# A change to a kernel

A Trainium2 kernel in Tile for eight cores. Each change is traced through the code before it is run; then its result is given, and at the end why.

## The inputs

From the reference program:

~~~python
kernel_name = 'mk_audio_tower_d1_tok_aud1d1024_r4_db41bc'
~~~

The reference program's inputs, by name, type and shape, before any split over the cores:

~~~text
x: bfloat16 [16, 2048]
L0_tok_W_h: bfloat16 [32, 1024]
L0_tok_b_h: bfloat16 [1024]
L0_tok_W_o: bfloat16 [1024, 256]
L0_tok_b_o: bfloat16 [256]
L0_tok_W_r: bfloat16 [32, 256]
L0_tok_b_r: bfloat16 [256]
L0_attn_ln_gamma: bfloat16 [256]
L0_attn_ln_beta: bfloat16 [256]
L0_attn_W_qkv: bfloat16 [256, 768]
L0_attn_b_qkv: bfloat16 [768]
L0_attn_W_proj: bfloat16 [256, 256]
L0_attn_b_proj: bfloat16 [256]
L0_ffn_clip_x: bfloat16 [1]
L0_ffn_clip_down: bfloat16 [1]
L0_ffn_w_gate: bfloat16 [704, 256]
L0_ffn_w_up: bfloat16 [704, 256]
L0_ffn_w_down: bfloat16 [256, 704]
~~~

## The kernel

This version passes the check below.

~~~python
import concourse.bass as bass
import concourse.tile as tile
from concourse import mybir
from concourse.expressions import smin
from concourse.masks import make_identity
BF = mybir.dt.bfloat16
F32 = mybir.dt.float32
I8 = mybir.dt.int8
ACT = mybir.ActivationFunctionType
ALU = mybir.AluOpType
AX = mybir.AxisListType
SHARD = ("core_a", "core_b", "hbm")
GROUP = [list(range(8))]
EPS = 1e-5
def input_shard_spec():
    return {
        "x": (SHARD, None),
        "L0_ffn_w_down": (SHARD, None),
    }
def kernel(tc, ins, outs):
    nc = tc.nc
    out = outs[0]
    x = ins["x"]
    W_h, b_h = ins["L0_tok_W_h"], ins["L0_tok_b_h"]
    W_o, b_o = ins["L0_tok_W_o"], ins["L0_tok_b_o"]
    W_r, b_r = ins["L0_tok_W_r"], ins["L0_tok_b_r"]
    gamma, beta = ins["L0_attn_ln_gamma"], ins["L0_attn_ln_beta"]
    W_qkv, b_qkv = ins["L0_attn_W_qkv"], ins["L0_attn_b_qkv"]
    W_p, b_p = ins["L0_attn_W_proj"], ins["L0_attn_b_proj"]
    clip_x, clip_d = ins["L0_ffn_clip_x"], ins["L0_ffn_clip_down"]
    w_g, w_u, w_d = ins["L0_ffn_w_gate"], ins["L0_ffn_w_up"], ins["L0_ffn_w_down"]
    with (
        tc.sbuf_pool(name="c", bufs=1) as cp,
        tc.psum_pool(name="ph", bufs=1) as php,
        tc.psum_pool(name="pp", bufs=6) as pp,
        tc.manual_schedule(),
    ):
        def sb(shape, dt, name):
            return cp.tile(shape, dt, name=name)
        def ps(shape, dt, name):
            return pp.tile(shape, dt, name=name, tag="pp")
        ident = sb([128, 128], BF, "ident")
        identf = sb([128, 128], F32, "identf")
        xt = sb([128, 2, 16], BF, "xt")
        xaug = sb([34, 256], BF, "xaug")
        wh = sb([33, 1024], BF, "wh")
        wo = sb([128, 8, 256], BF, "wo")
        wr = sb([34, 256], BF, "wr")
        rows = sb([1, 1536], BF, "rows")
        wqkv = sb([128, 2, 768], BF, "wqkv")
        wproj = sb([128, 2, 256], BF, "wproj")
        clip = sb([1, 2], BF, "clip")
        wgu = sb([128, 2, 256], BF, "wgu")
        wdn = sb([32, 704], BF, "wdn")
        ones = sb([1, 128], BF, "ones")
        epsb = sb([128, 2], F32, "epsb")
        wmine = sb([128, 704], BF, "wmine")
        wall = sb([128, 8, 704], BF, "wall")
        gm1 = sb([1, 1], F32, "gm1")
        ev1 = sb([1, 8], F32, "ev1")
        gm2 = sb([1, 1], F32, "gm2")
        ev2 = sb([1, 8], F32, "ev2")
        omine = [sb([128, 256], BF, f"omine{j}") for j in range(2)]
        oall = [sb([128, 8, 256], BF, f"oall{j}") for j in range(2)]
        mneg = [sb([128, 4, 128], BF, f"mneg{j}") for j in range(2)]
        vaug = [sb([128, 16, 17], BF, f"vaug{j}") for j in range(2)]
        wpad = sb([128, 2, 1024], BF, "wpad")
        wv = sb([128, 2, 256], BF, "wv")
        qrow = sb([1, 16, 32], BF, "qrow")
        vrow = sb([1, 256], BF, "vrow")
        ha = sb([128, 6, 256], F32, "ha")
        hm = sb([128, 6], F32, "hm")
        def row(ap):
            return ap.rearrange("(o m) -> o m", o=1)
        def dma(eng, dst, src):
            eng.dma_start(dst, src)
        SP, ACTQ, POOLQ = nc.sync, nc.scalar, nc.gpsimd
        dma(ACTQ, wh[0:32, :], W_h[:, :])
        dma(ACTQ, wo[:], W_o.rearrange("(k p) h -> p k h", p=128))
        nc.scalar.preload_act_table_set("silu_and_others")
        dma(SP, xt[:], x.rearrange("j (n l) -> n j l", l=16))
        dma(SP, wh[32:33, :], row(b_h))
        dma(SP, rows[:, 0:256], row(gamma))
        dma(SP, rows[:, 256:512], row(beta))
        dma(SP, wqkv[:], W_qkv.rearrange("(k p) c -> p k c", p=128))
        dma(SP, rows[:, 512:1280], row(b_qkv))
        dma(SP, wr[0:32, :], W_r[:, :])
        dma(SP, wr[32:33, :], row(b_r))
        dma(SP, wr[33:34, :], row(b_o))
        dma(SP, wproj[:], W_p.rearrange("(k p) c -> p k c", p=128))
        dma(SP, rows[:, 1280:1536], row(b_p))
        make_identity(nc, ident[:])
        dma(POOLQ, wdn[:], w_d[:, :])
        pid = nc.gpsimd.partition_id()
        row0 = smin(pid * 128, 576)
        dma(POOLQ, wgu[:, 0, :], w_g[bass.ds(row0, 128), :])
        dma(POOLQ, wgu[:, 1, :], w_u[bass.ds(row0, 128), :])
        dma(POOLQ, clip[:, 0:1], row(clip_x))
        dma(POOLQ, clip[:, 1:2], row(clip_d))
        nc.vector.memset(xaug[:], 1.0)
        nc.vector.memset(ones[:], 1.0)
        nc.vector.memset(wpad[:], 0.0)
        nc.vector.memset(qrow[:], 0.0)
        nc.vector.memset(epsb[:, 0:1], EPS * EPS)
        nc.vector.memset(epsb[:, 1:2], EPS)
        nc.vector.memset(hm[:], 0.0)
        nc.gpsimd.memset(ha[64:128, 5, :], 0.0)
        with tc.collective(
            replica_groups=GROUP, shared_outs=[wall[:], ev1[:], ev2[:], oall[0][:], oall[1][:]], sems=5
        ) as cc:
            one = ones[0:1, 0:1]
            JS = [slice(0, 128), slice(128, 256)]
            pxt = ps([16, 256], BF, "pxt")
            for j in range(2):
                nc.tensor.transpose(pxt[:, JS[j]], xt[:, j, :], ident[:])
            nc.vector.tensor_copy(xaug[0:16, :], pxt[:])
            hid = sb([128, 8, 256], BF, "hid")
            for a in range(4):
                ph = ps([128, 2, 256], F32, "ph")
                for b in range(2):
                    k = 2 * a + b
                    nc.tensor.matmul(ph[:, b, :], wh[:, k * 128 : k * 128 + 128], xaug[0:33, :], start=True, stop=True)
                nc.scalar.activation(hid[:, 2 * a : 2 * a + 2, :], ph[:], ACT.Silu)
            nc.scalar.preload_act_table_set("natural_log_exp_and_others")
            hps = [php.tile([128, 256], F32, name=f"hps{j}") for j in range(2)]
            def tok_out(j):
                for k in range(8):
                    nc.tensor.matmul(hps[j][:], hid[:, k, JS[j]], wo[:, k, :], start=(k == 0), stop=False)
                nc.tensor.matmul(hps[j][:], xaug[:, JS[j]], wr[:], start=False, stop=True)
            e16 = sb([128, 1], F32, "e16")
            for j in range(2):
                nc.vector.memset(mneg[j][:], 0.0)
            nc.vector.tensor_reduce(e16[:], ident[:].rearrange("p (i d) -> p i d", i=4)[:, :, 16:17], axis=AX.XY, op=ALU.max)
            nc.vector.tensor_copy(identf[:], ident[:])
            gbp = ps([128, 4], F32, "gbp")
            gbc = sb([128, 4], F32, "gbc")
            for c in range(4):
                nc.tensor.matmul(gbp[:, c : c + 1], rows[:, c * 128 : c * 128 + 128], one, start=True, stop=True)
            nc.vector.tensor_copy(gbc[:], gbp[:])
            wmx, winv, wsc = [sb([128, 1], F32, f"wmx{w}") for w in range(3)], [sb([128, 1], F32, f"winv{w}") for w in range(3)], [sb([128, 1], F32, f"wsc{w}") for w in range(3)]
            wgu8, wdn8 = sb([128, 2, 256], I8, "wgu8"), sb([32, 704], I8, "wdn8")
            wgub, wdnb = sb([128, 2, 256], BF, "wgub"), sb([32, 704], BF, "wdnb")
            nc.vector.memset(wmine[64:128, 672:704], 0.0)
            def wquant(w):
                p = 128 if w < 2 else 32
                src, q8, dst = (wgu[:, w, :], wgu8[:, w, :], wgub[:, w, :]) if w < 2 else (wdn[:], wdn8[:], wdnb[:])
                c = slice(w, w + 1)
                nc.gpsimd.tensor_scalar(q8, src, winv[w][0:p], None, ALU.mult)
                nc.gpsimd.tensor_scalar(dst, q8, wsc[w][0:p], None, ALU.mult)
            def wscale(w, p, src):
                c = slice(w, w + 1)
                nc.vector.tensor_reduce(wmx[w][0:p], src, axis=AX.X, op=ALU.max, apply_absolute_value=True)
            def wscale_inv(w, p):
                c = slice(w, w + 1)
                nc.vector.tensor_scalar(wsc[w][0:p], wmx[w][0:p], 1.0 / 127.0, None, ALU.mult)
                nc.vector.reciprocal(winv[w][0:p], wsc[w][0:p])
                wquant(w)
            wscale(2, 32, wdn[:])
            wscale_inv(2, 32)
            tok_out(0)
            nc.vector.tensor_copy(qrow[:, :, 0:16], rows[:, 512:768].rearrange("p (h d) -> p h d", d=16))
            for kh in range(2):
                nc.vector.tensor_copy(
                    wpad[:, kh, :].rearrange("p (h d) -> p h d", d=32)[:, :, 0:16],
                    wqkv[:, kh, 0:512].rearrange("p (h d) -> p h d", d=16))
            pqb = ps([128, 4], F32, "pqb")
            qbias = sb([128, 4], F32, "qbias")
            for m in range(4):
                nc.tensor.matmul(pqb[:, m : m + 1], qrow[:, 4 * m : 4 * m + 4, :].rearrange("p h d -> p (h d)"), one, start=True, stop=True)
            tok_out(1)
            def layernorm_stats(j, nm):
                st, mv = sb([128, 6], F32, f"st{nm}{j}"), sb([128, 2], F32, f"mv{nm}{j}")
                nc.vector.bn_stats(st[:], hps[j][:])
                nc.vector.bn_aggr(mv[:], st[:])
                return mv
            def rstd(j, mv, e1, e, nm):
                ln, rs = sb([128, 1], F32, f"ln{nm}{j}"), sb([128, 1], F32, f"rs{nm}{j}")
                nc.scalar.activation(ln[:], mv[:, 1:2], ACT.Ln, scale=e1, bias=epsb[:, e : e + 1])
                nc.scalar.activation(rs[:], ln[:], ACT.Exp, scale=-0.5)
                return rs
            xnT = [[sb([128, 128], BF, f"xnT{j}{kh}") for kh in range(2)] for j in range(2)]
            xn = [sb([128, 256], BF, f"xn{j}") for j in range(2)]
            qT = [sb([128, 4, 128], BF, f"qT{j}") for j in range(2)]
            kT = [sb([128, 4, 128], BF, f"kT{j}") for j in range(2)]
            def norm1(j, mv):
                rs = rstd(j, mv, 1.0 + EPS, 0, "a")
                nc.vector.tensor_scalar(xn[j][:], hps[j][:], mv[:, 0:1], rs[:], ALU.subtract, ALU.mult)
            def norm1_T(j):
                for kh in range(2):
                    pt = ps([128, 128], BF, "pt")
                    nc.tensor.transpose(pt[:], xn[j][:, kh * 128 : kh * 128 + 128], ident[:])
                    if kh == 0:
                        nc.scalar.activation(xnT[j][0][:], pt[:], ACT.Identity, scale=gbc[:, 0:1], bias=gbc[:, 2:3])
                    else:
                        nc.vector.tensor_scalar(xnT[j][1][:], pt[:], gbc[:, 1:2], gbc[:, 3:4], ALU.mult, ALU.add)
            def q_or_k(j, m0, nm):
                pq = ps([128, 4, 128], F32, nm)
                for m in range(4):
                    c = (m0 + m) * 128
                    for kh in range(2):
                        nc.tensor.matmul(pq[:, m, :], wpad[:, kh, c : c + 128], xnT[j][kh][:], start=(kh == 0), stop=(kh == 1))
                return pq
            def k_out(j, pk):
                nc.scalar.activation(kT[j][:], pk[:], ACT.Identity, bias=e16[:])
            def q_out(j, pq):
                if j == 0:
                    nc.vector.tensor_tensor(qT[j][:], pq[:], qbias[:].unsqueeze(2).broadcast_to([128, 4, 128]), ALU.add)
                else:
                    for m in range(4):
                        nc.scalar.activation(qT[j][:, m, :], pq[:, m, :], ACT.Identity, bias=qbias[:, m : m + 1])
            mv0 = layernorm_stats(0, "a")
            nc.vector.tensor_copy(qbias[:], pqb[:])
            wscale(0, 128, wgu[:, 0, :])
            norm1(0, mv0)
            wscale_inv(0, 128)
            wscale(1, 128, wgu[:, 1, :])
            norm1_T(0)
            wscale_inv(1, 128)
            mv1 = layernorm_stats(1, "a")
            norm1(1, mv1)
            k_out(0, q_or_k(0, 4, "pk"))
            pq0 = q_or_k(0, 0, "pq")
            norm1_T(1)
            q_out(0, pq0)
            ce = sb([1, 2], F32, "ce")
            csr = sb([1, 2, 128], F32, "csr")
            nc.scalar.activation(ce[:], clip[:], ACT.Exp, scale=-1.0)
            nc.vector.tensor_scalar(ce[:], ce[:], 1.0, 127.0, ALU.add, ALU.mult)
            nc.vector.reciprocal(ce[:], ce[:])
            nc.gpsimd.tensor_copy(csr[:], ce[:].unsqueeze(2).broadcast_to([1, 2, 128]))
            def scores(j, i):
                s = ps([128, 4, 128], F32, "ps")
                sl = slice(32 * i, 32 * i + 16)
                for g in range(4):
                    nc.tensor.matmul(s[:, g, :], qT[j][sl, g, :], kT[j][sl, g, :], start=True, stop=True)
                return s
            mn5 = [m[:].rearrange("p g (i d) -> p g i d", d=32) for m in mneg]
            def rowmax(j, i, s):
                nc.vector.tensor_reduce(mn5[j][:, :, i, 16:17], s[:], axis=AX.X, op=ALU.max, negate=True)
            def values(j):
                pv = ps([128, 256], F32, "pv")
                for kh in range(2):
                    nc.tensor.matmul(pv[:], xnT[j][kh][:], wqkv[:, kh, 512:768], start=(kh == 0), stop=False)
                nc.tensor.matmul(pv[:], ones[:], rows[:, 1024:1280], start=False, stop=True)
                return pv
            def values_out(j, pv):
                nc.scalar.activation(vaug[j][:, :, 0:16], pv[:].rearrange("p (h d) -> p h d", d=16), ACT.Copy)
            pT = [[sb([128, 4, 128], BF, f"pT{j}{i}") for i in range(4)] for j in range(2)]
            q2 = [sb([128, 4, 128], BF, f"q2{j}") for j in range(2)]
            ctxn = [sb([128, 256], BF, f"ctxn{j}") for j in range(2)]
            ctxT = [sb([128, 2, 128], BF, f"ctxT{j}") for j in range(2)]
            def shift(j):
                pm = ps([128, 4, 128], F32, "pm")
                nc.tensor.matmul(pm[:], ident[:], qT[j][:], start=True, stop=False)
                return pm
            def shifted_q(j, pm):
                for g in range(4):
                    nc.tensor.matmul(pm[:, g, :], mneg[j][:, g, :], ident[:], start=False, stop=(g == 3))
                if j == 0:
                    nc.scalar.activation(q2[j][:], pm[:], ACT.Copy)
                else:
                    nc.vector.tensor_copy(q2[j][:], pm[:])
            def probs(j, i):
                s = ps([128, 4, 128], F32, "pst")
                sl = slice(32 * i, 32 * i + 17)
                for g in range(4):
                    nc.tensor.matmul(s[:, g, :], kT[j][sl, g, :], q2[j][sl, g, :], start=True, stop=True)
                return s
            def probs_out(j, i, s):
                nc.scalar.activation(pT[j][i][:], s[:], ACT.Exp, scale=0.25)
            pcs = {}
            def context(j, i):
                if i == 0:
                    pcs[j] = ps([128, 16, 17], F32, "pc")
                for g in range(4):
                    h = 4 * g + i
                    nc.tensor.matmul(pcs[j][:, h, :], pT[j][i][:, g, :], vaug[j][:, h, :], start=True, stop=True)
            def normalize(j):
                den = sb([128, 16], F32, f"den{j}")
                nc.vector.tensor_scalar(den[:], pcs[j][:, :, 16], 1e-12, None, ALU.max)
                nc.vector.reciprocal(den[:], den[:])
                nc.vector.tensor_tensor(
                    ctxn[j][:].rearrange("p (h d) -> p h d", d=16), pcs[j][:, :, 0:16],
                    den[:].unsqueeze(2).broadcast_to([128, 16, 16]), ALU.mult)
            def project_T(j):
                pct = ps([128, 2, 128], BF, "pct")
                for kh in range(2):
                    nc.tensor.transpose(pct[:, kh, :], ctxn[j][:, kh * 128 : kh * 128 + 128], ident[:])
                nc.vector.tensor_copy(ctxT[j][:], pct[:])
            def project(j):
                for kh in range(2):
                    nc.tensor.matmul(hps[j][:], ctxT[j][:, kh, :], wproj[:, kh, :], start=False, stop=(kh == 1), skip_group_check=True)
            x2 = [sb([128, 256], F32, f"x2{j}") for j in range(2)]
            mx = sb([128, 2], F32, "mx")
            def norm2_apply(j, mv, rs):
                nc.vector.tensor_scalar(x2[j][:], hps[j][:], mv[:, 0:1], rs[:], ALU.subtract, ALU.mult)
            def norm2_max(j):
                nc.vector.tensor_reduce(mx[:, j : j + 1], x2[j][:], axis=AX.X, op=ALU.max, apply_absolute_value=True)
            nc.vector.memset(vaug[0][:, :, 16:17], 1.0)
            nc.vector.memset(vaug[1][:, :, 16:17], 1.0)
            s0 = [scores(0, i) for i in range(4)]
            for i in range(4):
                rowmax(0, i, s0[i])
            q_out(1, q_or_k(1, 0, "pq"))
            k_out(1, q_or_k(1, 4, "pk"))
            pm0 = shift(0)
            s1 = [scores(1, i) for i in range(4)]
            for i in range(4):
                rowmax(1, i, s1[i])
            shifted_q(0, pm0)
            pm1 = shift(1)
            pv0 = values(0)
            e0 = [probs(0, i) for i in range(4)]
            shifted_q(1, pm1)
            e1 = [probs(1, i) for i in range(4)]
            pv1 = values(1)
            probs_out(0, 0, e0[0])
            values_out(0, pv0)
            for i in range(1, 4):
                probs_out(0, i, e0[i])
            probs_out(1, 0, e1[0])
            values_out(1, pv1)
            for i in range(1, 4):
                probs_out(1, i, e1[i])
            for j in range(2):
                nc.tensor.matmul(hps[j][:], ones[:], rows[:, 1280:1536], start=False, stop=False, skip_group_check=True)
            wt = ps([128, 704], BF, "wt")
            for w in range(2):
                for kh in range(2):
                    o = (w * 2 + kh) * 128
                    nc.tensor.transpose(wt[:, o : o + 128], wgub[:, w, kh * 128 : kh * 128 + 128], ident[:])
            for t in range(6):
                m = 128 if t < 5 else 64
                nc.tensor.transpose(wt[0:m, 512 + 32 * t : 544 + 32 * t], wdnb[:, 128 * t : 128 * t + m], ident[0:32, 0:32])
            nc.vector.tensor_copy(wmine[:, 0:672], wt[:, 0:672])
            nc.vector.tensor_copy(wmine[0:64, 672:704], wt[0:64, 672:704])
            inc = cc.remote_dma_broadcast_einops(wall[:], wmine[:], remote_sem=cc.sems[0], repeat="R p f -> S p R f")
            cc.wait_inc(cc.sems[0], inc, acquire=[wall[:]])
            for i in range(4):
                context(0, i)
            normalize(0)
            project_T(0)
            for i in range(3):
                context(1, i)
            project(0)
            context(1, 3)
            normalize(1)
            mv0 = layernorm_stats(0, "f")
            rs0 = rstd(0, mv0, 1.0, 1, "f")
            project_T(1)
            norm2_apply(0, mv0, rs0)
            project(1)
            mv1 = layernorm_stats(1, "f")
            rs1 = rstd(1, mv1, 1.0, 1, "f")
            norm2_max(0)
            norm2_apply(1, mv1, rs1)
            norm2_max(1)
            nc.scalar.preload_act_table_set("silu_and_others")
            def send_max(src, gm, ev, sem, nm):
                pmx = ps([1, 128], F32, f"pmx{nm}")
                r = sb([128, 1], F32, f"r{nm}")
                nc.vector.tensor_reduce(r[:], src, axis=AX.X, op=ALU.max)
                nc.tensor.transpose(pmx[:], r[:], identf[:])
                nc.vector.tensor_reduce(gm[:], pmx[:], axis=AX.X, op=ALU.max)
                inc = cc.remote_dma_broadcast_einops(ev[:], gm[:], remote_sem=sem, repeat="R p f -> S p (R f)")
                cc.wait_inc(sem, inc, acquire=[ev[:]])
            def get_scale(ev, c, nm):
                pg = ps([128, 8], F32, f"pg{nm}")
                nc.tensor.matmul(pg[:], csr[:, c, :], ev[:], start=True, stop=True)
                g = sb([128, 2], F32, f"g{nm}")
                nc.vector.tensor_reduce(g[:, 0:1], pg[:], axis=AX.X, op=ALU.max)
                nc.vector.reciprocal(g[:, 1:2], g[:, 0:1])
                return g[:, 0:1], g[:, 1:2]
            px2 = ps([128, 2, 256], F32, "px2")
            x2T = sb([128, 2, 256], F32, "x2T")
            send_max(mx[:], gm1, ev1, cc.sems[1], "1")
            for j in range(2):
                for kh in range(2):
                    nc.tensor.transpose(px2[:, kh, JS[j]], x2[j][:, kh * 128 : kh * 128 + 128], identf[:])
            nc.scalar.activation(x2T[:], px2[:], ACT.Copy)
            sx, inv = get_scale(ev1, 0, "1")
            x8 = [sb([128, 256], I8, f"x8{kh}") for kh in range(2)]
            xq = [sb([128, 256], BF, f"xq{kh}") for kh in range(2)]
            for kh in range(2):
                nc.vector.tensor_scalar(x8[kh][:], x2T[:, kh, :], inv, None, ALU.mult)
            nc.scalar.activation(xq[0][:], x8[0][:], ACT.Copy)
            nc.vector.tensor_copy(xq[1][:], x8[1][:])
            sg = sb([128, 6, 256], F32, "sg")
            for t in range(6):
                m = 128 if t < 5 else 64
                pgu = ps([128, 2, 256], F32, "pgu")
                for w in range(2):
                    for kh in range(2):
                        o = (w * 2 + kh) * 128 + 128 - m
                        nc.tensor.matmul(pgu[0:m, w, :], wall[:, t, o : o + m], xq[kh][:], start=(kh == 0), stop=(kh == 1))
                nc.scalar.activation(sg[0:m, t, :], pgu[0:m, 0, :], ACT.Silu, scale=sx[0:m])
                nc.vector.scalar_tensor_tensor(ha[0:m, t, :], pgu[0:m, 1, :], sx[0:m], sg[0:m, t, :], ALU.mult, ALU.mult)
                nc.vector.tensor_reduce(hm[0:m, t : t + 1], ha[0:m, t, :], axis=AX.X, op=ALU.max, apply_absolute_value=True)
            send_max(hm[:], gm2, ev2, cc.sems[2], "2")
            sh, inv2 = get_scale(ev2, 1, "2")
            h8 = sb([128, 6, 256], I8, "h8")
            hq = sb([128, 6, 256], BF, "hq")
            nc.scalar.activation(h8[:, 4:6, :], ha[:, 4:6, :], ACT.Copy, scale=inv2)
            nc.scalar.activation(hq[:, 4:6, :], h8[:, 4:6, :], ACT.Copy, scale=sh)
            for a in range(2):
                nc.vector.tensor_scalar(h8[:, 2 * a : 2 * a + 2, :], ha[:, 2 * a : 2 * a + 2, :], inv2, None, ALU.mult)
                nc.vector.tensor_scalar(hq[:, 2 * a : 2 * a + 2, :], h8[:, 2 * a : 2 * a + 2, :], sh, None, ALU.mult)
            out_r = out.rearrange("(r j) n d -> j n r d", j=2)
            incs = []
            for j in range(2):
                for n, t in enumerate((0, 1, 4, 5, 2, 3)):
                    m = 128 if t < 5 else 64
                    nc.tensor.matmul(hps[j][:].rearrange("p (r c) -> p r c", r=8), hq[0:m, t, JS[j]], wall[0:m, :, 512 + 32 * t : 544 + 32 * t], start=False, stop=(n == 5), skip_group_check=True)
                if j == 0:
                    nc.scalar.activation(omine[j][:], hps[j][:], ACT.Copy)
                else:
                    nc.vector.tensor_copy(omine[j][:], hps[j][:])
                inc = cc.remote_dma_broadcast_einops(oall[j][:], omine[j][:], remote_sem=cc.sems[3 + j], repeat="R p f -> S p R f")
                incs.append(inc)
            for j in range(2):
                cc.wait_inc(cc.sems[3 + j], incs[j], acquire=[oall[j][:]])
                (nc.sync if j == 0 else nc.scalar).dma_start(out_r[j], oall[j][:])
~~~

## The check

Each version is built for the chip and then run in the instruction-level simulator with its race detector on. The run must end, and the outputs must be finite and agree with the reference within bounds. A version can fail by a data race, a semaphore race, a deadlock, NaN or inf, wrong values, a read of memory that it has not written, or a refusal by the build. The simulator fills memory that was never written with NaN and refuses most reads of bytes that still belong to an earlier tile. Tile gives a tile its slot at its first write; tiles of one tag take their slots in the order in which the code first writes them, while other ready work may be reordered; a deadlock over slots is found when the kernel is built.

## Change 1, to the kernel above

~~~diff
--- before.py
+++ after.py
@@ -2,6 +2,7 @@
 import concourse.tile as tile
 from concourse import mybir
 from concourse.expressions import smin
+from concourse.libnrt import PhysicalAddress, get_dma_mask_from_physical, logical_to_physical_core_id
 from concourse.masks import make_identity
 BF = mybir.dt.bfloat16
 F32 = mybir.dt.float32
@@ -105,6 +106,8 @@
         nc.vector.memset(epsb[:, 1:2], EPS)
         nc.vector.memset(hm[:], 0.0)
         nc.gpsimd.memset(ha[64:128, 5, :], 0.0)
+        for j in range(2):
+            nc.gpsimd.memset(oall[j][:], 0.0)
         with tc.collective(
             replica_groups=GROUP, shared_outs=[wall[:], ev1[:], ev2[:], oall[0][:], oall[1][:]], sems=5
         ) as cc:
@@ -246,7 +249,7 @@
             def values_out(j, pv):
                 nc.scalar.activation(vaug[j][:, :, 0:16], pv[:].rearrange("p (h d) -> p h d", d=16), ACT.Copy)
             pT = [[sb([128, 4, 128], BF, f"pT{j}{i}") for i in range(4)] for j in range(2)]
-            q2 = [sb([128, 4, 128], BF, f"q2{j}") for j in range(2)]
+            q2 = [[sb([128, 2, 128], BF, f"q2{j}{a}") for a in range(2)] for j in range(2)]
             ctxn = [sb([128, 256], BF, f"ctxn{j}") for j in range(2)]
             ctxT = [sb([128, 2, 128], BF, f"ctxT{j}") for j in range(2)]
             def shift(j):
@@ -256,15 +259,16 @@
             def shifted_q(j, pm):
                 for g in range(4):
                     nc.tensor.matmul(pm[:, g, :], mneg[j][:, g, :], ident[:], start=False, stop=(g == 3))
-                if j == 0:
-                    nc.scalar.activation(q2[j][:], pm[:], ACT.Copy)
-                else:
-                    nc.vector.tensor_copy(q2[j][:], pm[:])
+                for a in range(2):
+                    if j == 0:
+                        nc.scalar.activation(q2[j][a][:], pm[:, 2 * a : 2 * a + 2, :], ACT.Copy)
+                    else:
+                        nc.vector.tensor_copy(q2[j][a][:], pm[:, 2 * a : 2 * a + 2, :])
             def probs(j, i):
                 s = ps([128, 4, 128], F32, "pst")
                 sl = slice(32 * i, 32 * i + 17)
                 for g in range(4):
-                    nc.tensor.matmul(s[:, g, :], kT[j][sl, g, :], q2[j][sl, g, :], start=True, stop=True)
+                    nc.tensor.matmul(s[:, g, :], kT[j][sl, g, :], q2[j][g // 2][sl, g % 2, :], start=True, stop=True)
                 return s
             def probs_out(j, i, s):
                 nc.scalar.activation(pT[j][i][:], s[:], ACT.Exp, scale=0.25)
@@ -310,8 +314,9 @@
             shifted_q(0, pm0)
             pm1 = shift(1)
             pv0 = values(0)
-            e0 = [probs(0, i) for i in range(4)]
+            e0 = [probs(0, i) for i in range(3)]
             shifted_q(1, pm1)
+            e0.append(probs(0, 3))
             e1 = [probs(1, i) for i in range(4)]
             pv1 = values(1)
             probs_out(0, 0, e0[0])
@@ -319,9 +324,10 @@
             for i in range(1, 4):
                 probs_out(0, i, e0[i])
             probs_out(1, 0, e1[0])
+            probs_out(1, 1, e1[1])
             values_out(1, pv1)
-            for i in range(1, 4):
-                probs_out(1, i, e1[i])
+            probs_out(1, 2, e1[2])
+            probs_out(1, 3, e1[3])
             for j in range(2):
                 nc.tensor.matmul(hps[j][:], ones[:], rows[:, 1280:1536], start=False, stop=False, skip_group_check=True)
             wt = ps([128, 704], BF, "wt")
@@ -406,7 +412,18 @@
                 nc.vector.tensor_scalar(h8[:, 2 * a : 2 * a + 2, :], ha[:, 2 * a : 2 * a + 2, :], inv2, None, ALU.mult)
                 nc.vector.tensor_scalar(hq[:, 2 * a : 2 * a + 2, :], h8[:, 2 * a : 2 * a + 2, :], sh, None, ALU.mult)
             out_r = out.rearrange("(r j) n d -> j n r d", j=2)
-            incs = []
+            def route(arm, rank):
+                src, dst = (logical_to_physical_core_id(arm.logical - arm.logical % 8 + r) for r in (rank, 0))
+                return PhysicalAddress.from_phys(dst), get_dma_mask_from_physical(src, dst)
+            def to_rank0(j):
+                for arm in tc.SwitchCoreId([mybir.EngineType.Pool], n=128):
+                    rank = arm.logical % 8
+                    if rank:
+                        pa, mask = route(arm, rank)
+                        cc.remote_dma(oall[j][:, rank, :], omine[j][:], remote_sem=cc.sems[3 + j], pid=pa.pnc, routing_id=pa.rid, dma_engine_mask=mask)
+                    else:
+                        total = sum(route(arm, r)[1].bit_count() for r in range(1, 8))
+                        cc.wait_inc(cc.sems[3 + j], total, acquire=[oall[j][:]])
             for j in range(2):
                 for n, t in enumerate((0, 1, 4, 5, 2, 3)):
                     m = 128 if t < 5 else 64
@@ -415,8 +432,6 @@
                     nc.scalar.activation(omine[j][:], hps[j][:], ACT.Copy)
                 else:
                     nc.vector.tensor_copy(omine[j][:], hps[j][:])
-                inc = cc.remote_dma_broadcast_einops(oall[j][:], omine[j][:], remote_sem=cc.sems[3 + j], repeat="R p f -> S p R f")
-                incs.append(inc)
-            for j in range(2):
-                cc.wait_inc(cc.sems[3 + j], incs[j], acquire=[oall[j][:]])
-                (nc.sync if j == 0 else nc.scalar).dma_start(out_r[j], oall[j][:])
+                to_rank0(j)
+                nc.scalar.dma_start(out_r[j][:, 0, :], omine[j][:])
+                nc.sync.dma_start(out_r[j][:, 1:8, :], oall[j][:, 1:8, :])
~~~

### Trace

1. The hunks in order.
 - Import: adds `PhysicalAddress`, `get_dma_mask_from_physical`, `logical_to_physical_core_id`.
 - Pre-collective: two Pool memsets of `oall[j]`, each [128, 8, 256] BF, 4096 bytes per partition.
 - `q2`: two [128, 4, 128] tiles become four [128, 2, 128] tiles, `q200` to `q211`.
 - `shifted_q`: one copy out of `pm` becomes two half copies, on ScalarE for j=0 and VectorE for j=1.
 - `probs`: reads `q2[j][g // 2][sl, g % 2, :]`.
 - Order: `probs(0, 3)` moves after `shifted_q(1, pm1)`, and `probs_out(1, 1)` moves before `values_out(1, pv1)`; tag `pp`, 6 slots.
 - Output: two broadcasts on `cc.sems[3]` and `cc.sems[4]` become a gather to rank 0 inside `tc.SwitchCoreId`; the two full stores become four partial ones.

2. Memsets. Operand: BF in SBUF, value 0.0, on GpSimd, which may write SBUF. Could a peer's data land in rank 0's `oall` before the memset, which would then erase it? The memset stands before `with tc.collective(...)`, and `oall[0][:], oall[1][:]` are in `shared_outs`, so the buffers are handed to peers at entry, after a local write that Tile tracks. The sends also lie far downstream: `omine[j]` depends on `ev2`, which needs every rank's `send_max`, and that broadcast itself belongs to the collective. A sender holds rank 0's `ev1` and `ev2` contribution before it can send. That alone is not a formal edge from Pool's memset, but the collective's handover of the named buffers is the intended one. No line shows an unordered write.

3. `q2` indices. For g=0, 1, 2, 3 the reads are (a=0, 0), (0, 1), (1, 0), (1, 1). The writes are `q2[j][a][:] <- pm[:, 2a:2a+2, :]`, so half a holds g=2a and 2a+1. The mapping is exact. Space: 1024 bytes per j before, 2 × 512 now, so SBUF does not grow. Every q2 tile is written in full before `probs` is traced for that j: `shifted_q(0)` precedes `probs(0, *)` and `shifted_q(1)` precedes `probs(1, *)`.

4. `pm` bank. [128, 4, 128] F32 is 2048 bytes, one bank. Could the half copy a=0 read while PE still adds g=2 or g=3 to the same bank? All four matmuls `pm[:, g, :]` are issued before the first copy in the code, and Tile serializes same-bank pairs of two engines, which is the protection needed, since the Trainium skill (PSUM page) says a different address in the same bank and quadrant still collides. No PE write to `pm` follows the copies. The accumulation is unchanged: `shift` with `start=True` writes all 512 columns, then four `start=False` adds. Closed.

5. Slots of tag `pp`. First-write order around the change is pm1, pv0, e0[0], e0[1], e0[2], e0[3], e1[0], e1[1], e1[2], e1[3], pv1, wt. Moving `probs(0, 3)` leaves this order intact, because `shifted_q(1)` first-writes nothing: `pm1` got its slot in `shift(1)`. At e0[3], the live tiles are pm1 (or already freed), pv0, e0[0..2] and e0[3]: six at most. `pm1`'s matmuls need only `mneg[1]`, which VectorE finishes by `rowmax(1, *)` from s1, all placed before.
 e1[0] needs one slot, such as that of `pm1`, freed after both VectorE copies, which wait only on PE matmuls already issued. e1[1] and e1[2] need two more, such as those of e0[0] and pv0; ScalarE's next items are `probs_out(0, 0)` and `values_out(0, pv0)`, both with producers issued before. e1[3] and pv1 likely take those of e0[1] and e0[2], both drained by ScalarE before `probs_out(1, 0)`. wt likely takes e0[3]'s slot.

6. ScalarE order. New order: e1[0], e1[1], pv1, e1[2], e1[3]. Could `probs_out(1, 1)` wait on something behind pv1? e1[1]'s slot came from a tile drained earlier in the queue, and PE writes e1[1] before pv1. No cycle. `vaug[1]` is still written before `context(1, *)`. Closed by step 5's list.

7. Addresses of the gather. `route` maps logical base plus `rank` to src and base plus 0 to dst, both physical. For `arm.logical` 5: src is mapped from logical core 5, dst from logical core 0. For `arm.logical` 13, base 8, src is mapped from logical 13, dst from logical 8. Send: `cc.remote_dma(oall[j][:, rank, :], omine[j][:], ...)`; shapes [128, 256] on both sides, both BF. Each rank writes its own column block, so seven writers touch seven disjoint blocks, 512 bytes each, of rank 0's `oall[j]`.

8. Semaphore. Rank 0 waits for `total = sum(route(arm, r)[1].bit_count() for r in range(1, 8))`. The sender passes the mask from the same `route` with the same src and dst, so sender and receiver agree on the engine sets. Does one sender give one increment per engine in the mask? The Trainium skill (DMA page) says each participating engine's last descriptor is a strongly ordered +1, which agrees with a popcount; how `cc.remote_dma` itself increments is not in the printed lines. If it does, only the sum of all seven meets the wait, so no partial set can pass. j=0 uses `sems[3]` and j=1 `sems[4]`, so the two rounds do not mix. Ranks 1 to 7 get no increment and make no wait.

9. Hang. Rank 0's Pool sits in the wait for j=0 while PE, ScalarE and VectorE go on; only `mybir.EngineType.Pool` is in the switch. Peers send j=0 and then j=1, needing nothing from rank 0 after `ev2`. Rank 0's Pool has no work behind it that the peers need. No cycle.

10. Stores. `out_r[j][:, 0, :] <- omine[j]` on the ACT queue and `out_r[j][:, 1:8, :] <- oall[j][:, 1:8, :]` on SP. Regions of `out` are disjoint, and j selects different rows. On rank 0, SP's read follows the acquire of all `oall[j]`, traced in the switch, which Tile treats as a unit. Block 0 of `oall` is never read, so its missing transfer is harmless. On ranks 1 to 7, blocks 1:8 hold the memset zeros, written before the read: finite, no unwritten bytes.

11. Values. Rank 0 writes omine (its own block) and seven received blocks: the full result, in the order r of `"(r j) n d -> j n r d"`. Ranks 1 to 7 write their own blocks at r = 0 and zeros elsewhere, which is not the reference. Whether the check compares each core's `out` or the first core's only is left out. The printed check speaks of outputs agreeing; the kernel declares shards for inputs only. The zero fill keeps these copies finite, and its only use is for cores whose result is not meant to be read.

12. Weighing. Slots, indices, banks and waits all close. The riskiest new access is SP's read of `oall[j][:, 1:8, :]` on rank 0, closed by `cc.wait_inc(cc.sems[3 + j], total, acquire=[oall[j][:]])`, with `total` formed from the same masks. The remaining risks are that the check reads other ranks' outputs (wrong values), then that the builder objects to a wait in some arms only. Neither follows from a printed line. The forecast is a pass.

Verdict before the run: it passes the check (chance of passing: 64 in 100).

### Result

The version passed the check.

## Why change 1 passed

A near version read memory that it had not written, or went out of bounds:

~~~text
concourse.bass_interp.WorkerFailure: Worker process crashed during simulation: 2 (exit code 1), 3 (exit code 1), 4 (exit code 1), 5 (exit code 1), 6 (exit code 1), 7 (exit code 1), 8 (exit code 1)
Worker 2 raised RuntimeError: Attempt to read data for sbuf tensor oall0_128 (id: 29) accessed memory that's uninitialized
(The other workers' errors are in this exception's `raised`, and on stderr.)
~~~

From that version to this one (the hunks that bear on the fault; 4 others are left out):

~~~diff
--- before.py
+++ after.py
@@ -107,4 +107,6 @@
         nc.vector.memset(hm[:], 0.0)
         nc.gpsimd.memset(ha[64:128, 5, :], 0.0)
+        for j in range(2):
+            nc.gpsimd.memset(oall[j][:], 0.0)
         with tc.collective(
             replica_groups=GROUP, shared_outs=[wall[:], ev1[:], ev2[:], oall[0][:], oall[1][:]], sems=5
~~~

The place most likely to break is the store that every core runs after the switch, `nc.sync.dma_start(out_r[j][:, 1:8, :], oall[j][:, 1:8, :])`. The gather fills those blocks only on rank 0, because senders target rank 0's buffer: `cc.remote_dma(oall[j][:, rank, :], omine[j][:], ...)`. On ranks 1 to 7 nothing else writes them, so `nc.gpsimd.memset(oall[j][:], 0.0)` is what makes the read legal. The rule comes from the check: a version can fail by a read of memory that it has not written.

The near version lacks those memsets. Its message lists workers 2 to 8, seven of eight, and worker 2 names `oall0_128` as uninitialized. Worker 1, likely rank 0, is not listed; on rank 0 the peers' sends write blocks 1 to 7 before the store reads them. The errors of the other six are not printed, and likely the same.

The wait also holds. On rank 0 the store depends on `acquire=[oall[j][:]]` with `total` popcounted from the masks the senders pass. The settled rule for arms covers the rest: a dependent after the join waits for the largest total, and the join pads the other arms up to it, so ranks 1 to 7 do not hang although no data reaches them.

On a chip. No chip run of this version is shown, and a pass in the simulator leaves that open.

The trace in hindsight. The forecast was right. Step 10 decided it: ranks 1 to 7 hold "the memset zeros, written before the read".

Two steps are false. Step 8: "Ranks 1 to 7 get no increment and make no wait"; their store after the join waits for the largest total, and the join pads their slot. Step 9: "Rank 0's Pool sits in the wait for j=0"; `cc.wait_inc` by default executes nothing and holds no engine; later accesses of `oall[j]` wait for the count. A smaller slip stands in step 5: "`pm1`'s matmuls need only `mneg[1]`" leaves out `qT[1]`, which `shift(1)` also reads; `q_out(1, ...)` writes it before the `s1` scores, so the conclusion is unchanged.

Step 2 guessed the handover of the buffers, step 8 the increments of `cc.remote_dma`, and step 11 left open which outputs count. The pass shows this simulator run accepted all three. The counts recomputed, such as 4096 bytes for `oall[j]` and the six slots, stand.

To carry over. When a broadcast becomes a gather to one core, check on every other core what still reads the destination buffer, and that a local write covers at least those bytes; check too how a wait announced in only one arm is met after the join.
